# Single-input VectorE reductions interleaved with the one-hot batches of the first three node-tile pairs

A Trainium2 kernel in raw Bass, reviewed for correctness before it was run.

## The reference

~~~python
import numpy as np
import jax
import jax.numpy as jnp
def _softmax(x, axis=-1):
    return jax.nn.softmax(x, axis=axis)
def _gelu(x):
    return jax.nn.gelu(x, approximate=True)
def _silu(x):
    return jax.nn.silu(x)
def _sigmoid(x):
    return jax.nn.sigmoid(x)
def _layernorm(x, axis=-1, eps=1e-05):
    m = jnp.mean(x, axis=axis, keepdims=True)
    v = jnp.var(x, axis=axis, keepdims=True)
    return (x - m) / jnp.sqrt(v + eps)
def _scatter_add(tgt, idx, src, axis=0):
    return tgt.at[idx].add(src)
def _segment_sum(src, seg, n):
    return jax.ops.segment_sum(src, seg, n)
kernel_name = 'mk_gnn_preln_d1_gnn_r8_1a4c0d'
def setup_inputs(seed: int=0):
    np.random.seed(seed)
    _w = jnp.asarray
    def _rec_inputs():
        import jax
        import jax.numpy as jnp
        _gk = jax.random.key(seed)
        x = -0.0005121 + 1.001 * jax.random.normal(jax.random.fold_in(_gk, 1), (6250, 64), jnp.float32)
        _s = jax.random.randint(jax.random.fold_in(_gk, 2), (100000,), 0, 6250, jnp.int32)
        _d = jax.random.randint(jax.random.fold_in(_gk, 3), (100000,), 0, 6250, jnp.int32)
        _loop = jnp.arange(6250, dtype=jnp.int32)
        src = jnp.concatenate([_s, _d, _loop])
        dst = jnp.concatenate([_d, _s, _loop])
        _o = jnp.argsort(dst, stable=True)
        src = src[_o]
        dst = dst[_o]
        edge_attr_64 = -8.16379e-05 + 0.999858 * jax.random.normal(jax.random.fold_in(_gk, 12), (206250, 64), jnp.float32)
        return (x, src, dst, edge_attr_64)
    x, src, dst, edge_attr_64 = _rec_inputs()
    def _L0_gnn_setup():
        import jax, jax.numpy as jnp
        import numpy as np
        N_NODES = 6250
        N_EDGES = 200000
        HID = 64
        key = jax.random.key(seed)
        ks = jax.random.split(key, 8)
        node_feat = jax.random.normal(ks[0], (N_NODES, HID), dtype=jnp.float32)
        edge_feat = jax.random.normal(ks[1], (N_EDGES, HID), dtype=jnp.float32)
        src = jax.random.randint(ks[2], (N_EDGES,), 0, N_NODES, dtype=jnp.int32)
        dst = jax.random.randint(ks[3], (N_EDGES,), 0, N_NODES, dtype=jnp.int32)
        s1 = 1.0 / np.sqrt(HID)
        s2 = 1.0 / np.sqrt(2 * HID)
        W1 = jax.random.uniform(ks[4], (HID, 2 * HID), jnp.float32, -s1, s1)
        b1 = jax.random.uniform(ks[5], (2 * HID,), jnp.float32, -s1, s1)
        W2 = jax.random.uniform(ks[6], (2 * HID, HID), jnp.float32, -s2, s2)
        b2 = jax.random.uniform(ks[7], (HID,), jnp.float32, -s2, s2)
        return {'node_feat': node_feat, 'edge_feat': edge_feat, 'src': src, 'dst': dst, 'W1': W1, 'b1': b1, 'W2': W2, 'b2': b2}
    _L0_gnn_all = _L0_gnn_setup()
    _L0_gnn_in = {k: v for k, v in _L0_gnn_all.items() if k in ('W1', 'b1', 'W2', 'b2')}
    del _L0_gnn_all
    return {'x': x, 'src': src, 'dst': dst, 'edge_attr_64': edge_attr_64, 'L0_gnn_W1': _L0_gnn_in['W1'], 'L0_gnn_b1': _L0_gnn_in['b1'], 'L0_gnn_W2': _L0_gnn_in['W2'], 'L0_gnn_b2': _L0_gnn_in['b2']}
def reference(x, src, dst, edge_attr_64, L0_gnn_W1, L0_gnn_b1, L0_gnn_W2, L0_gnn_b2):
    import jax
    import jax.numpy as jnp
    def _L0_gnn_ref(node_feat, edge_feat, src, dst, W1, b1, W2, b2):
        import jax, jax.numpy as jnp
        import numpy as np
        N_NODES = 6250
        N_EDGES = 200000
        HID = 64
        msg = node_feat[src] + edge_feat
        agg = jax.ops.segment_sum(msg, dst, num_segments=node_feat.shape[0])
        h = jax.nn.relu(agg @ W1 + b1)
        return h @ W2 + b2
    h = jnp.maximum(_layernorm(x, axis=-1), 0.0)
    x = x + _L0_gnn_ref(h, edge_attr_64, src, dst, L0_gnn_W1, L0_gnn_b1, L0_gnn_W2, L0_gnn_b2)
    return x
_drawn_inputs = setup_inputs
def setup_inputs(seed=0):
    import zlib
    import numpy as np
    out = dict(_drawn_inputs(seed))
    spreads = {}
    factors = {'L0_gnn_b1': 7.07, 'L0_gnn_b2': 3.761}
    for name, (base, spread) in spreads.items():
        noise = np.random.default_rng([zlib.crc32(name.encode()), seed]).standard_normal(out[name].shape)
        drawn = base * np.exp(spread * noise) if base else spread * noise
        out[name] = jnp.asarray(drawn.astype(out[name].dtype))
    for name, factor in factors.items():
        out[name] = (out[name] * factor).astype(out[name].dtype)
    return out
~~~

## The kernel before

This version passed the check below.

Parts that the change does not touch are left out, as marked.

~~~python
import numpy as np
import concourse.bass as bass
from concourse import mybir
from contextlib import ExitStack
def build_gnn_layer(nc, x, src, dst, edge, w1, b1, w2, b2, out):
    f32, i32, bf16 = mybir.dt.float32, mybir.dt.int32, mybir.dt.bfloat16
    ALU = mybir.AluOpType
    ACT = mybir.ActivationFunctionType
    AX = mybir.AxisListType
    P = 128
    N, F = x.shape
    E = dst.shape[0]
    HID = w1.shape[1]
    EPS = 1e-5
    NT = -(-N // P)
    NLAST = N - (NT - 1) * P
    SLOTS = 64
    LAST = NT // 2
    DTS = LAST + 1
    HALF = 56
    assert NT % 2 == 1 and 2 * HALF >= NLAST and HALF % 8 == 0
    ROWP, STEP = 125, 66
    PER = E // ROWP
    PR = PER // STEP
    ROWS = ROWP * PR
    assert ROWS * STEP == E
    ROWS_16, LAST_16 = 112, 96
    CK, KK, W = 18, 2, 24
    CHUNK = P * KK
    RANGE = CK * CHUNK
    SLOT_EDGES = 4
    PIECE = 3
    PIECES = CK // PIECE
    TILES_E = CK * KK
    BATCH = 26
    ROUNDS, STEPS = 5, 15
    HI = 50
    FAR_NODE = -1.0
    LO_SHIFT, LO_BIT, HI_BITS = 9, 0x80, 0x40000000
    LO_STEP = 1 << LO_SHIFT
    BATCHES = [[26, 26, 26, 25, 25], [19, 19, 18]]
    assert sum(BATCHES[0]) == P and sum(BATCHES[1]) == HALF and max(BATCHES[0]) == BATCH
    def batches_of(j):
        return len(BATCHES[j // LAST])
# ... lines 45 to 51 left out
        return 3 * batches_of(j)
    def step_index(j, u):
        return STEPS * j + u
    def step_pairs(j, u):
        pairs = batch_pairs(j, u // 3)
        cuts = [-(-pairs * k // 3) for k in range(4)]
        return cuts[u % 3], cuts[u % 3 + 1]
    def counted_after(n):
        j = min(n // ROUNDS, LAST)
        return step_index(j, 3 * (n - ROUNDS * j) + 2) + 1
    def tiles_in(j):
        return 2 if j < LAST else 1
    def share(number, first, last, turn):
        if not first <= turn <= last:
            return range(0)
        n, t = last - first + 1, turn - first
        return range(number * t // n, number * (t + 1) // n)
    h_dram = nc.dram_tensor("h_rows", (P * NT, F), f32, kind="Internal").ap()
    comb_dram = nc.dram_tensor("comb_rows", (E + SLOTS, 2), i32, kind="Internal").ap()
    ctx = ExitStack()
    with ctx:
        def sb(name, shape, dt=f32):
            return ctx.enter_context(nc.sbuf_tensor(name, shape, dt))
        def ps(name, shape, dt=f32):
            return ctx.enter_context(nc.psum_tensor(name, shape, dt))
        def sem(name):
            return ctx.enter_context(nc.semaphore(name))
        x_sb = sb("x_sb", [P, NT, F])
        h_sb = sb("h_sb", [P, NT, F])
        h_parts = sb("h_parts", [P, NT, 3, F], bf16)
        counts = [sb(f"counts{b}", [P, NT, 2 * P], bf16) for b in range(2)]
        arena = [counts[b][:, :, :].rearrange("p s q -> p (s q)") for b in range(2)]
        edges = [sb(f"edges{b}", [P, CK, KK * F]) for b in range(SLOT_EDGES)]
        e_hot = [sb(f"e_hot{b}", [P, TILES_E, W]) for b in range(2)]
        lo_hot = [sb(f"lo_hot{b}", [P, BATCH, P], bf16) for b in range(2)]
        hi_hot = [sb(f"hi_hot{b}", [P, BATCH, HI], bf16) for b in range(2)]
        dst_sb = sb("dst_sb", [ROWP, PER + 1], i32)
        comb_sb = arena[0][0:ROWP, 0:4 * PER]
        src_sb = lo_hot[1][:, :, :].rearrange("p i w -> p (i w)")[0:ROWP, 0:2 * PER].bitcast(i32)
        a_eq = arena[0][0:ROWP, 4 * PER:4 * PER + PR * HI]
        assert 4 * PER + PR * HI <= NT * 2 * P and 2 * PER <= BATCH * P
        sq_sb = arena[1][:, 0:2 * NT * F].bitcast(f32).rearrange("p (t f) -> p t f", f=F)
        l_hot = arena[1][0:ROWP, 2 * NT * F:2 * NT * F + PR * P]
        a_lt = arena[1][0:ROWP, 2 * NT * F + PR * P:2 * NT * F + PR * (P + HI)]
        assert 2 * NT * F + PR * (P + HI) <= NT * 2 * P
        agg = arena[0].bitcast(f32)
        comb_words = comb_sb.bitcast(i32).rearrange("p (e q) -> p e q", q=2)[:, :, 0]
        lo_words = e_hot[0][:, :, :].rearrange("p i w -> p (i w)")[:, 0:P].bitcast(i32)
        comb_nodes = comb_sb.bitcast(f32).rearrange("p (e q) -> p e q", q=2)[:, :, 1]
        rest_sb = sq_sb
        def tops(ap):
            return ap[:, :, :].rearrange("p t f -> p (t f)").bitcast(bf16).rearrange("p (t f q) -> p t f q", t=NT, q=2)[:, :, :, 1]
        out_of_order = h_sb[0:ROWP, :, :].rearrange("p t f -> p (t f)")[:, 0:PER]
        first_a = sb("first_a", [ROWP, PR], i32)
        first_b = sb("first_b", [ROWP, PR], i32)
        first_af = sb("first_af", [ROWP, PR, 2], bf16)
        first_bf = sb("first_bf", [ROWP, PR, 2], bf16)
        row_i = sb("row_i", [P, NT], i32)
        row_base = sb("row_base", [P, NT])
        rp_f = sb("rp_f", [P, NT + 1])
        cnt = [sb(f"cnt{b}", [P, 2]) for b in range(2)]
        node_f = sb("node_f", [P, NT + 1])
        g2 = [sb(f"g2_{b}", [P, 2, STEP], i32) for b in range(2)]
        below = [sb(f"below{b}", [P, 2, STEP], bf16) for b in range(2)]
        ell_idx = [sb(f"ell_idx{b}", [P, 2], i32) for b in range(2)]
        ell = [sb(f"ell{b}", [P, 2, SLOTS, 2], i32) for b in range(2)]
        hi_m = [sb(f"hi_m{b}", [P, 2 * SLOTS], bf16) for b in range(2)]
        codes = [sb(f"codes{b}", [P, 2, P, 2], bf16) for b in range(2)]
        r0_f = sb("r0_f", [1, NT])
        r0_i = sb("r0_i", [1, NT], i32)
        dst_rows = [sb(f"dst_rows{b}", [2 * CK, CHUNK], i32) for b in range(2)]
        rel_rows = [sb(f"rel_rows{b}", [2 * CK, CHUNK]) for b in range(2)]
        tile_base = sb("tile_base", [2 * CK, 1])
        rel_sb = [sb(f"rel_sb{b}", [P, 2, CK, KK]) for b in range(2)]
        pad_sb = sb("pad_sb", [SLOTS, 2])
        low_row = sb("low_row", [P, 2, CK])
        win_tab = sb("win_tab", [P, 2, CK, W])
        iota_lo = sb("iota_lo", [P, P], bf16)
        iota_hi = sb("iota_hi", [P, HI], bf16)
        lo_table = sb("lo_table", [P, P], bf16)
        hi_table = sb("hi_table", [P, HI], bf16)
        iota_w = sb("iota_w", [P, W])
        iota_p = sb("iota_p", [P, 1])
        low_raw = sb("low_raw", [P, 20])
        ones = sb("ones", [P, 2 * P])
        ones_b = sb("ones_b", [P, P], bf16)
        wide = sb("wide", [P, 2 * P])
        ident = wide[:, P - 1:2 * P - 1]
        next_a, next_b = wide[:, P:2 * P], wide[:, 0:P]
        ident_b = sb("ident_b", [P, P], bf16)
        mean = sb("mean", [P, NT])
        var = sb("var", [P, NT])
        std = sb("std", [P, NT])
        rstd = sb("rstd", [P, NT])
        eps_col = sb("eps_col", [P, 1])
        w1_sb = sb("w1_sb", [2 * F, HID])
        w2_sb = sb("w2_sb", [HID, F])
        b1_col = sb("b1_col", [HID, 1])
        b2_all = sb("b2_all", [P, F])
        agg_sb = sb("agg_sb", [P, 2 * P])
        hid_sb = sb("hid_sb", [P, 2 * P])
        o_sb = [sb(f"o_sb{b}", [P, 2, F]) for b in range(2)]
        far_w = sb("far_w", [P, 6])
        far_t = sb("far_t", [P, 6])
        far_d = sb("far_d", [P, 3, NT])
        far_c = sb("far_c", [P, 2, 2, CK])
        worst = sb("worst", [P, 1])
        flag_f = sb("flag_f", [1, 1])
        flag_i = sb("flag_i", [1, 1], i32)
        g_dst = sb("g_dst", [P, 1], i32)
        g_src = sb("g_src", [P, 1], i32)
        g_rel = sb("g_rel", [P, 1])
        g_far = sb("g_far", [P, 1])
        g_hot = e_hot[0][:, :, :].rearrange("p i w -> p (i w)")[:, 0:P]
        g_msg = e_hot[1][:, :, :].rearrange("p i w -> p (i w)")[:, 0:2 * F].rearrange("p (m f) -> p m f", m=2)
        count_ps = [ps(f"count_ps{b}", [P, 2, 512]) for b in range(3)]
        sum_ps = [ps(f"sum_ps{b}", [P, 512]) for b in range(2)]
        def hid_ps(f):
            return sum_ps[f % 2][:, 0:2 * P]
        def out_ps(f):
            return sum_ps[f % 2][:, 2 * P:2 * P + 2 * F]
        def codes_ps(j):
            return sum_ps[(j + 1) % 2][:, 3 * P:4 * P].bitcast(bf16)
        def rel_ps(j):
            return sum_ps[j % 2][:, 0:KK * 2 * CK]
        row_ps = sum_ps[0][:, 0:NT]
        shift_ps = sum_ps[LAST % 2][:, 260:261]
        next_ps = sum_ps[LAST % 2][:, 264:264 + NT]
        base_ps = sum_ps[LAST % 2][:, 320:320 + NT]
        worst_ps = sum_ps[(LAST + 1) % 2][:, 3 * P:4 * P]
        SLICES = 4
        CUTS = [NT * s // SLICES for s in range(SLICES + 1)]
        ACT_SLICES = 2
        dst_in, next_in, w_in = sem("dst_in"), sem("next_in"), sem("w_in")
        src_in = sem("src_in")
        x_zero = sem("x_zero")
        x_in = [sem(f"x_in{s}") for s in range(SLICES)]
        const_made, pool_step, dve_step = sem("const_made"), sem("pool_step"), sem("dve_step")
        comb_made, comb_out = sem("comb_made"), sem("comb_out")
        first_made, rows_found, rows_made_idx = sem("first_made"), sem("rows_found"), sem("rows_made_idx")
        mean_made, centered, mean_sub, squared, var_made, std_made = (
            sem("mean_made"), sem("centered"), sem("mean_sub"), sem("squared"), sem("var_made"), sem("std_made"))
        h_made, h_out, part_made, rest_made = sem("h_made"), sem("h_out"), sem("part_made"), sem("rest_made")
        rest_in_parts = sem("rest_in_parts")
        bias_added = sem("bias_added")
        rows_in = [sem("rows_in0"), sem("rows_in1")]
        below_made, cnt_made, rp_made = sem("below_made"), sem("cnt_made"), sem("rp_made")
        shifted, shift_made = sem("shifted"), sem("shift_made")
        idx_made, r0_set, r0_made = sem("idx_made"), sem("r0_set"), sem("r0_made")
        ell_in = [sem("ell_in0"), sem("ell_in1")]
        matched, turned, codes_made = sem("matched"), sem("turned"), sem("codes_made")
        hots_made, counted, copied = sem("hots_made"), sem("counted"), sem("copied")
        dst_rows_in = [sem("dst_rows_in0"), sem("dst_rows_in1")]
        rel_made, rel_turned, rel_copied, e_hots = sem("rel_made"), sem("rel_turned"), sem("rel_copied"), sem("e_hots")
        edges_in = [sem(f"edges_in{b}") for b in range(SLOT_EDGES)]
        edges_done, sums_done = sem("edges_done"), sem("sums_done")
        agg_copied, hid_made, relu_made = sem("agg_copied"), sem("hid_made"), sem("relu_made")
        rows_made, rows_added = sem("rows_made"), sem("rows_added")
        rows_out = [sem("rows_out0"), sem("rows_out1")]
        far_found, far_read, worst_made, worst_turned, flag_made = (
            sem("far_found"), sem("far_read"), sem("worst_made"), sem("worst_turned"), sem("flag_made"))
        def bc(ap, shape):
            return ap.to_broadcast(shape)
        with nc.Block() as block:
            def x_slice_dmas(s):
                return (CUTS[s] < NT - 1) + 2 * (CUTS[s + 1] == NT)
            row_groups = [slice(0, ROWS_16), slice(ROWS_16, ROWP)]
            last_groups = [slice(0, LAST_16), slice(LAST_16, NLAST)]
            def edge_rows(ap):
                return ap[0:E].rearrange("(p e) -> p e", p=ROWP)
            @block.sync
            def _(sp):
                for rows in row_groups:
                    sp.dma_start(dst_sb[rows, 0:PER], edge_rows(dst)[rows, :]).then_inc(dst_in, 16)
                for rows in row_groups:
                    sp.dma_start(src_sb[rows, :], edge_rows(src)[rows, :]).then_inc(src_in, 16)
                for s in range(SLICES):
                    lo, hi = CUTS[s], CUTS[s + 1]
                    full = min(hi, NT - 1)
                    sp.dma_start(x_sb[:, lo:full, :],
                                 x[lo * P:full * P, :].rearrange("(t p) f -> p t f", p=P)).then_inc(x_in[s], 16)
# ... lines 233 to 393 left out
            def _(pool):
# ... lines 395 to 414 left out
                table(iota_p[:, :], [[0, 1]], 0, 1)
                table(iota_w[:, :], [[1, W]], 0)
                table(low_raw[:, :], [[31, 5], [8, 4]], -8)
                chain(table(node_f[:, :], [[P, NT + 1]], 0, 1))
# ... lines 419 to 423 left out
                def edge_tables():
                    last_shift = float(NLAST - (31 * 4 + 16))
                    nc.gpsimd.tensor_scalar(tile_base[:, :], iota_p[0:2 * CK, :], float(CK), None, ALU.is_ge)
                    nc.gpsimd.tensor_scalar(low_row[:, 0, :], low_raw[:, 0:CK], 0.0, float(P - W), ALU.max, ALU.min)
                    chain(nc.gpsimd.tensor_scalar(low_row[:, 1, :], low_raw[:, 0:CK], last_shift, 0.0, ALU.add, ALU.max))
                    nc.gpsimd.tensor_scalar(tile_base[:, :], tile_base[:, :], float(P), None, ALU.mult)
                    chain(nc.gpsimd.tensor_scalar(low_row[:, 1, :], low_row[:, 1, :], float(P - W), None, ALU.min))
                    for v in range(2):
                        last = nc.gpsimd.tensor_tensor(
                            win_tab[:, v, :, :],
                            bc(iota_w[:, :].rearrange("p (o w) -> p o w", o=1), [P, CK, W]),
                            bc(low_row[:, v, :].rearrange("p (c o) -> p c o", o=1), [P, CK, W]), ALU.add)
                    chain(last)
# ... lines 437 to 503 left out
            def _(dve):
# ... lines 505 to 512 left out
                def sum_features(s):
                    at = slice(CUTS[s], CUTS[s + 1])
                    dve.wait_ge(x_in[s], 16 * x_slice_dmas(s))
                    chain(nc.vector.tensor_reduce(mean[:, at], x_sb[:, at, :], AX.X, ALU.add))
                def negative_mean(s):
                    at = slice(CUTS[s], CUTS[s + 1])
# ... lines 519 to 525 left out
                def variance(s):
                    at = slice(CUTS[s], CUTS[s + 1])
                    dve.wait_ge(squared, s + 1)
                    nc.vector.tensor_reduce(var[:, at], sq_sb[:, at, :], AX.X, ALU.add).then_inc(var_made, 1)
                def reciprocal_root():
                    dve.wait_ge(std_made, 1)
                    chain(nc.vector.reciprocal(rstd[:, :], std[:, :]))
                def normalize(first, last):
                    for s in range(first, last):
                        part = h_sb[:, CUTS[s]:CUTS[s + 1], :]
                        nc.vector.scalar_tensor_tensor(out=part, in0=part, scalar=0.0, in1=per_node(rstd, s),
                                                       op0=ALU.max, op1=ALU.mult).then_inc(h_made, 1)
                def find_rows():
                    dve.wait_ge(dst_in, 32)
                    firsts = dst_sb[:, 0:PER:STEP]
                    nc.vector.tensor_scalar(first_a[:, :], firsts, 7, None, ALU.logical_shift_right)
                    chain(nc.vector.tensor_scalar(first_b[:, :], firsts, P - 1, None, ALU.bitwise_and))
                    for values, source in ((first_af, first_a), (first_bf, first_b)):
                        last = nc.vector.tensor_copy(values[:, :, :],
                                                     bc(source[:, :].rearrange("p (k o) -> p k o", o=1), [ROWP, PR, 2]))
                    chain(last)
                    dve.wait_ge(const_made, 1)
                    def against(out_ap, table_ap, values, width, op):
                        return nc.vector.tensor_tensor(
                            out_ap.rearrange("p (k w t) -> p k w t", w=width // 2, t=2),
                            bc(table_ap.rearrange("p (o w t) -> p o w t", o=1, t=2), [ROWP, PR, width // 2, 2]),
                            bc(values[:, :, :].rearrange("p k (o t) -> p k o t", o=1), [ROWP, PR, width // 2, 2]), op)
                    against(l_hot, iota_lo[0:ROWP, :], first_bf, P, ALU.is_gt)
                    against(a_eq, iota_lo[0:ROWP, 0:HI], first_af, HI, ALU.is_equal)
                    against(a_lt, iota_lo[0:ROWP, 0:HI], first_af, HI, ALU.is_gt).then_inc(first_made, 1)
                def pack_src():
                    dve.wait_ge(src_in, 32)
                    nc.vector.tensor_scalar(comb_words, src_sb, LO_SHIFT, HI_BITS + LO_BIT, ALU.logical_shift_left,
                                            ALU.bitwise_or).then_inc(comb_made, 1)
                def take_rows():
                    dve.wait_ge(rows_found, 1)
                    chain(nc.vector.tensor_scalar(row_base[:, :], row_ps, -1.0, 0.0, ALU.add, ALU.max))
                    nc.vector.tensor_copy(row_i[:, :], row_base[:, :]).then_inc(rows_made_idx, 1)
                    dve.wait_ge(rows_made_idx, 1)
                    chain(nc.vector.tensor_scalar(row_base[:, :], row_base[:, :], float(STEP), None, ALU.mult))
                def find_below(j):
                    n = tiles_in(j)
                    dve.wait_ge(rows_in[j % 2], 32 * (j // 2) + 16 * n)
                    nodes = node_f[:, 2 * j:2 * j + n].rearrange("p (h o) -> p h o", o=1)
                    nc.vector.tensor_tensor(below[j % 2][:, 0:n, :], g2[j % 2][:, 0:n, :],
                                            bc(nodes, [P, n, STEP]), ALU.is_lt).then_inc(below_made, 1)
                def count_below(j):
                    n = tiles_in(j)
                    find_below(j)
                    dve.wait_ge(below_made, j + 1)
                    nc.vector.tensor_reduce(cnt[j % 2][:, 0:n], below[j % 2][:, 0:n, :], AX.X, ALU.add).then_inc(cnt_made, 1)
                def rest_of_h():
                    dve.wait_ge(h_made, SLICES)
                    nc.vector.tensor_tensor(rest_sb, h_sb[:, :, :], tops(h_sb), ALU.subtract).then_inc(rest_made, 1)
                def rest_of_rest():
                    dve.wait_ge(rest_made, 1)
                    nc.vector.tensor_tensor(h_parts[:, :, 2, :], rest_sb, tops(rest_sb), ALU.subtract
                                            ).then_inc(rest_in_parts, 1)
                def set_pointers(j):
                    n = tiles_in(j)
                    dve.wait_ge(cnt_made, j + 1)
                    nc.vector.tensor_tensor(ell_idx[j % 2][:, 0:n], cnt[j % 2][:, 0:n], row_base[:, 2 * j:2 * j + n],
                                            ALU.add).then_inc(idx_made, 1)
                    nc.vector.tensor_tensor(rp_f[:, 2 * j:2 * j + n], cnt[j % 2][:, 0:n], row_base[:, 2 * j:2 * j + n],
                                            ALU.add).then_inc(rp_made, 1)
                def match(j):
                    dve.wait_ge(ell_in[j % 2], 32 * (j // 2 + 1))
                    if j >= 2:
                        dve.wait_ge(turned, j - 1)
                    words = ell[j % 2][:, :, :, :].rearrange("p h s w -> p (h s w)")
                    nodes, his = words.bitcast(f32)[:, 1::2], words.bitcast(bf16)[:, 1::4]
                    for h in range(2):
                        at = slice(h * SLOTS, (h + 1) * SLOTS)
                        col = 2 * j + h
                        last = nc.vector.scalar_tensor_tensor(out=hi_m[j % 2][:, at], in0=nodes[:, at],
                                                              scalar=node_f[:, col:col + 1], in1=his[:, at],
                                                              op0=ALU.not_equal, op1=ALU.add)
                    last.then_inc(matched, 1)
                def hots(j, b):
                    n = batch_index(j, b)
                    pairs = batch_pairs(j, b)
                    first = batch_first(j, b)
                    dve.wait_ge(codes_made, j + 1)
                    if n >= 2:
                        dve.wait_ge(counted, counted_after(n - 2))
                    def one(out_ap, table_ap, which, width):
                        return nc.vector.tensor_tensor(
                            out_ap.rearrange("p i (a t) -> p i a t", t=2),
                            bc(table_ap.rearrange("p (o a t) -> p o a t", o=1, t=2), [P, pairs, width // 2, 2]),
                            bc(codes[j % 2][:, which, first:first + pairs, :].rearrange("p i (o t) -> p i o t", o=1),
                               [P, pairs, width // 2, 2]), ALU.is_equal)
                    one(lo_hot[n % 2][:, 0:pairs, :], lo_table[:, :], 0, P)
                    one(hi_hot[n % 2][:, 0:pairs, :], hi_table[:, :], 1, HI).then_inc(hots_made, 1)
                def edge_hots(m, h):
                    dve.wait_ge(rel_copied, m + 1)
                    t = 2 * m + h
                    if m >= 1:
                        dve.wait_ge(edges_done, t - 1)
                    nc.vector.tensor_tensor(
                        e_hot[h][:, :, :].rearrange("p (c k) w -> p c k w", k=KK),
                        bc(win_tab[:, m // LAST, :, :].rearrange("p c (o w) -> p c o w", o=1), [P, CK, KK, W]),
                        bc(rel_sb[m % 2][:, h, :, :].rearrange("p c (k o) -> p c k o", o=1), [P, CK, KK, W]),
                        ALU.is_equal).then_inc(e_hots, 1)
                def add_rows(f):
                    n = tiles_in(f)
                    dve.wait_ge(rows_made, f + 1)
                    dve.wait_ge(bias_added, f + 1)
                    if f >= 2:
                        dve.wait_ge(rows_out[f % 2], 16 * (f // 2))
                    nc.vector.tensor_tensor(o_sb[f % 2][:, 0:n, :],
                                            out_ps(f)[:, 0:n * F].rearrange("p (h f) -> p h f", f=F),
                                            x_sb[:, 2 * f:2 * f + n, :], ALU.add).then_inc(rows_added, 1)
                def limits():
                    nc.vector.memset(far_t[:, 0:1], float(SLOTS))
                    nc.vector.memset(far_t[:, 5:6], 0.0)
                    for v in range(2):
                        nc.vector.tensor_scalar(far_c[:, v, 0, :], low_row[:, v, :], float(W - 1), iota_p[:, 0:1],
                                                ALU.add, ALU.is_lt)
                        last = nc.vector.tensor_scalar(far_c[:, v, 1, :], low_row[:, v, :], iota_p[:, 0:1], None, ALU.is_le)
                    chain(last)
                    chain(nc.vector.tensor_reduce(far_t[:, 1:5], far_c[:, :, :, :], AX.X, ALU.add))
                    nc.vector.tensor_scalar(far_t[:, 1:5:2], far_t[:, 1:5:2], -float(CHUNK), None, ALU.mult)
                    chain(nc.vector.tensor_scalar(far_t[:, 2:5:2], far_t[:, 2:5:2], float(CHUNK), None, ALU.mult))
                def how_far():
                    dve.wait_ge(far_found, 1)
                    nc.vector.tensor_tensor(far_d[:, 0, :], next_ps, rp_f[:, 0:NT], ALU.subtract)
                    chain(nc.vector.tensor_tensor(far_d[:, 1, :], base_ps, rp_f[:, 0:NT], ALU.subtract))
                    dve.sem_inc(far_read, 1)
                    dve.wait_ge(h_out, 16)
                    dve.wait_ge(next_in, 32)
                    nc.vector.memset(far_w[:, :], 0.0)
                    chain(nc.vector.tensor_tensor(out_of_order, dst_sb[:, 0:PER], dst_sb[:, 1:PER + 1], ALU.is_gt))
                    nc.vector.tensor_reduce(far_w[0:ROWP, 5:6], out_of_order, AX.X, ALU.max)
                    chain(nc.vector.tensor_tensor(far_d[:, 2, :], far_d[:, 0, :], far_d[:, 1, :], ALU.subtract))
                    nc.vector.tensor_reduce(far_w[:, 0:1], far_d[:, 0, :], AX.X, ALU.max)
                    nc.vector.tensor_reduce(far_w[:, 1:3], far_d[:, 1:3, 0:NT - 1], AX.X, ALU.max)
                    chain(nc.vector.tensor_copy(far_w[:, 3:5], far_d[:, 1:3, NT - 1]))
                    chain(nc.vector.tensor_tensor(far_w[:, :], far_w[:, :], far_t[:, :], ALU.subtract))
                    nc.vector.tensor_reduce(worst[:, :], far_w[:, :], AX.X, ALU.max).then_inc(worst_made, 1)
                def make_flag():
                    dve.wait_ge(worst_turned, 1)
                    chain(nc.vector.tensor_reduce(flag_f[:, :], worst_ps[0:1, :], AX.X, ALU.max))
                    chain(nc.vector.tensor_scalar(flag_f[:, :], flag_f[:, :], 0.0, 1.0, ALU.max, ALU.min))
                    nc.vector.tensor_copy(flag_i[:, :], flag_f[:, :]).then_inc(flag_made, 1)
                nc.vector.memset(x_sb[:, NT - 1, :], 0.0).then_inc(x_zero, 1)
                nc.vector.memset(eps_col[:, :], EPS)
                find_rows()
                pack_src()
                sum_features(0)
                take_rows()
                negative_mean(0).then_inc(mean_made, 1)
                sum_features(1)
                negative_mean(1).then_inc(mean_made, 1)
                for s in range(ACT_SLICES, SLICES):
                    subtract_mean(s)
                variance(0)
                count_below(0)
                set_pointers(0)
                for s in range(1, SLICES):
                    variance(s)
                count_below(1)
                set_pointers(1)
                reciprocal_root()
                normalize(0, ACT_SLICES)
                match(0)
                normalize(ACT_SLICES, SLICES)
                dve.wait_ge(const_made, 3)
                for j in range(DTS):
                    for b in range(batches_of(j)):
                        hots(j, b)
                        if j == 0 and b == 0:
                            rest_of_h()
                        if j == 0 and b == 2:
                            rest_of_rest()
                        if b == 0 and j >= 1:
                            edge_hots(j - 1, 0)
                        if b == 1 and j >= 1:
                            edge_hots(j - 1, 1)
                        if b == 2 and j + 1 < DTS:
                            match(j + 1)
                        if b == min(3, batches_of(j) - 1) and j >= 2:
                            add_rows(j - 2)
                        if b == 4 and j == LAST - 2:
                            dve.wait_ge(shifted, 1)
                            nc.vector.tensor_copy(ell_idx[LAST % 2][0:HALF, 1:2], shift_ps[0:HALF, :]).then_inc(shift_made, 1)
                        if b == (1 if j + 2 < LAST else 0) and j + 2 < DTS:
                            count_below(j + 2)
                        if b == (2 if j + 2 < LAST else 1) and j + 2 < DTS:
                            set_pointers(j + 2)
                edge_hots(DTS - 1, 0)
                limits()
                how_far()
                add_rows(DTS - 2)
                make_flag()
                add_rows(DTS - 1)
            @block.tensor
            def _(pe):
                pe.wait_ge(first_made, 1)
                for k in range(PR):
                    nc.tensor.matmul(row_ps, l_hot[:, k * P:(k + 1) * P], a_eq[:, k * HI:k * HI + NT],
                                     start=(k == 0), stop=False, skip_group_check=True)
                for k in range(PR):
                    last = nc.tensor.matmul(row_ps, ones_b[0:ROWP, :], a_lt[:, k * HI:k * HI + NT],
                                            start=False, stop=(k == PR - 1), skip_group_check=True)
                last.then_inc(rows_found, 1)
                pe.wait_ge(const_made, 2)
                def turn_codes(j):
                    pe.wait_ge(matched, j + 1)
                    if j >= 1:
                        pe.wait_ge(codes_made, j)
                    if j >= 3:
                        pe.wait_ge(rows_added, j - 2)
                    los = ell[j % 2][:, :, :, :].rearrange("p h s w -> p (h s w)").bitcast(bf16)[:, 0::4]
                    nc.tensor.transpose(codes_ps(j)[:, 0:P], los, ident_b[:, :])
                    nc.tensor.transpose(codes_ps(j)[:, P:2 * P], hi_m[j % 2][:, :], ident_b[:, :]).then_inc(turned, 1)
                def turn_rel(j):
                    n = tiles_in(j) * CK
                    pe.wait_ge(rel_made, j + 1)
                    if j >= 1:
                        pe.wait_ge(rel_copied, j)
                    if j >= 2:
                        pe.wait_ge(rows_added, j - 1)
                    for k in range(KK):
                        last = nc.tensor.transpose(rel_ps(j)[:, k * 2 * CK:k * 2 * CK + n],
                                                   rel_rows[j % 2][0:n, k:CHUNK:KK], ident[0:n, 0:n])
                    last.then_inc(rel_turned, 1)
                def count(j, u):
                    g = step_index(j, u)
                    n = batch_index(j, u // 3)
                    if u % 3 == 0:
                        pe.wait_ge(hots_made, n + 1)
                    if g >= 3:
                        pe.wait_ge(copied, g - 2)
                    a, b = step_pairs(j, u)
                    for i in range(b - a):
                        for h in range(2):
                            rows = slice(h * SLOTS, (h + 1) * SLOTS)
                            last = nc.tensor.matmul(count_ps[u % 3][:, h, i * NT:(i + 1) * NT],
                                                    lo_hot[n % 2][rows, a + i, :], hi_hot[n % 2][rows, a + i, 0:NT],
                                                    start=True, stop=True)
                    last.then_inc(counted, 1)
                def sum_cols(m):
                    return 2 * P if m < LAST else 2 * HALF
                parts = h_parts[:, :, :, :].rearrange("p s a f -> p s (a f)")
                def high_sums(m, his):
                    cols = sum_cols(m)
                    for s in his:
                        nc.tensor.matmul(sum_ps[m % 2][:, 0:cols], parts[:, s, 0:2 * F],
                                         counts[m % 2][:, s, 0:cols], start=(s == 0), stop=False,
                                         skip_group_check=True)
                def low_sums(m, his):
                    cols = sum_cols(m)
                    for s in his:
                        half = slice(s % 2 * F, s % 2 * F + F)
                        last = nc.tensor.matmul(sum_ps[m % 2][half, 0:cols], parts[:, s, 2 * F:3 * F],
                                                counts[m % 2][:, s, 0:cols], start=False, stop=False,
                                                skip_group_check=True)
                    return last
                def edge_sums(m, h, tiles):
                    t = 2 * m + h
                    for i in tiles:
# ... lines 787 to 797 left out
                raw = [31 * (c // 4) + 8 * (c % 4) - 8 for c in range(CK)]
                lows = [[min(max(r, 0), P - W) for r in raw],
                        [min(max(r + NLAST - (31 * 4 + 16), 0), P - W) for r in raw]]
                def hidden(f):
                    cols = 2 * P if f < LAST else 2 * HALF
# ... lines 803 to 814 left out
                HIGH = [0, 20, 20, 40, 40, 49]
                LOW = [0, 0, 5, 5, 17, 49]
# ... lines 817 to 880 left out
        G_TILES = E // P
        G_TWICE = (G_TILES + 1) * P - E
# ... lines 883 to 999 left out
def kernel(**inputs):
# ... lines 1001 to 1005 left out
    for name in names:
        a = np.ascontiguousarray(inputs[name])
        arrays[f"in_{name}"] = a
        args.append(nc.dram_tensor(f"in_{name}", a.shape, mybir.dt.from_np(a.dtype), kind="ExternalInput").ap())
    args.append(nc.dram_tensor("out_0", inputs["x"].shape, mybir.dt.float32, kind="ExternalOutput").ap())
# ... lines 1011 to 1013 left out
~~~

## The change

During the first three trips of the main VectorE loop, each batch of two-input one-hot comparisons is followed by a short reduction that reads a single SBUF tensor. A VectorE instruction with two SBUF inputs holds the read interface shared with GpSimd. The small `one_input` reduction therefore gives GpSimd's row work a gap to run in. The reduction takes the constant `iota_w` and writes a dedicated [P, 1] buffer, `spare`, that nothing reads, so the layer's results should not change.

~~~diff
--- before.py
+++ after.py
@@ -138,8 +138,9 @@
         wide = sb("wide", [P, 2 * P])
         ident = wide[:, P - 1:2 * P - 1]
         next_a, next_b = wide[:, P:2 * P], wide[:, 0:P]
         ident_b = sb("ident_b", [P, P], bf16)
+        spare = sb("spare", [P, 1])
         mean = sb("mean", [P, NT])
         var = sb("var", [P, NT])
         std = sb("std", [P, NT])
         rstd = sb("rstd", [P, NT])
@@ -615,8 +616,10 @@
                             bc(codes[j % 2][:, which, first:first + pairs, :].rearrange("p i (o t) -> p i o t", o=1),
                                [P, pairs, width // 2, 2]), ALU.is_equal)
                     one(lo_hot[n % 2][:, 0:pairs, :], lo_table[:, :], 0, P)
                     one(hi_hot[n % 2][:, 0:pairs, :], hi_table[:, :], 1, HI).then_inc(hots_made, 1)
+                def one_input():
+                    nc.vector.tensor_reduce(spare[:, :], iota_w[:, :], AX.X, ALU.max)
                 def edge_hots(m, h):
                     dve.wait_ge(rel_copied, m + 1)
                     t = 2 * m + h
                     if m >= 1:
@@ -692,8 +695,10 @@
                 dve.wait_ge(const_made, 3)
                 for j in range(DTS):
                     for b in range(batches_of(j)):
                         hots(j, b)
+                        if j < 3:
+                            one_input()
                         if j == 0 and b == 0:
                             rest_of_h()
                         if j == 0 and b == 2:
                             rest_of_rest()
~~~

## The check

The check is the build for the chip, then a run in the instruction-level simulator with its race detector on. The run must end, and the outputs must be finite and agree with the reference within bounds. The ways it can end:

A. it passes
B. a data race: two accesses to the same memory (SBUF, PSUM or DRAM) that nothing orders, a PSUM bank conflict among them
C. a semaphore race: a wait that different increments can meet, or an increment or clear that is not ordered with a wait and can change what the wait sees
D. deadlock or hang: instructions wait on each other for ever, whether the build finds the cycle, the simulator stops, or the run times out
E. NaN or inf turns up in an output or on the way
F. wrong values: finite, but they differ from the reference by more than the check allows
G. a read of memory that was never written or still holds another tile's data, or an access out of bounds
H. the build refuses the kernel: no space, an operand or instruction that the hardware rules do not allow, or a check of the builder such as low-precision accumulation
I. the chip stops the program with an error

## The review, before the run

The change adds one SBUF tensor and one VectorE instruction. The instruction is issued after `hots(j, b)` while `j < 3`, so it runs 3 × 5 = 15 times. The GpSimd motive agrees with the Trainium skill's SBUF page: a VectorE op with two SBUF inputs contends with GpSimd reads, and one with a single input, outside the 2-port perf modes, does not.

**Space.** `spare` costs 4 bytes per partition. The declared SBUF tensors sum to roughly 188 KB per partition, against about 208 KiB usable. The largest are `counts` at 50,176, `edges` at 36,864, `h_parts` at 18,816 and `lo_hot` at 13,312. It fits.

**Operands.** `tensor_reduce(spare[:, :], iota_w[:, :], AX.X, ALU.max)` has the same form as the existing reduction into `worst`. It is fp32 to fp32, [128, 24] to [128, 1], both starting at partition 0. No PSUM and no low-precision accumulation is involved.

**The read of `iota_w`.** GpSimd fills it in `table(iota_w[:, :], [[1, W]], 0)`, before `chain(table(node_f...))`. VectorE already reads `node_f` in `count_below(0)`, so whatever orders that read also covers the earlier `iota_w`. No later write to `iota_w` is visible. Uninitialised data and NaN are unlikely.

**Semaphore counts.** `one_input` neither increments nor waits. `hots_made`, `counted`, `codes_made`, `below_made` and `cnt_made` keep their totals. No wait can become unreachable.

**Values.** Nothing reads `spare`, so every output is computed as before.

**The writes to `spare`.** This is the place that deserves the least trust. It is one buffer, written 15 times, with no `chain` and no rotation. Ordering one write before the next needs a VectorE wait between them that depends on the completion of the first reduction, or of a later VectorE instruction.

- j = 0, b = 0 to b = 1: after the first reduction, `rest_of_h` waits on `h_made`, which `normalize` raised earlier. `hots(0, 1)` waits on `codes_made >= 1`, already met by the previous `hots`. With n = 1 it has no `counted` wait. Nothing covers the first reduction.
- b = 1 to b = 2: `count_below(2)` increments `below_made` after the reduction and then waits for it. This pair is ordered.
- b = 2 to b = 3: `rest_of_rest` waits on `rest_made`, raised back at b = 0. `match(1)` waits on `ell_in`, whose pointers were made before the loop. `set_pointers(2)` waits on `cnt_made >= 3`, from an instruction before this reduction. `hots(0, 3)` waits on `counted_after(1)`, which needs only `hots_made` = 2. Nothing covers it.
- b = 3 to b = 4: `hots(0, 4)` waits on `counted_after(2)`, which needs only `hots_made` = 3, raised before the b = 3 reduction.

So several write-after-write pairs on the same bytes have only VectorE program order between them. The `counted` wait lags by two batches, so it cannot cover the reduction one batch back.

Whether program order suffices depends on the detector. The Trainium skill's VectorE page says the drain between operations is not a data-visibility fence. The existing code treats same-engine hazards as needing semaphores. `take_rows` has `tensor_copy(row_i, row_base).then_inc(rows_made_idx, 1)` and at once `dve.wait_ge(rows_made_idx, 1)`, before it rewrites `row_base`. That wait protects a mere write-after-read on the same engine. `how_far` likewise places a `chain` between `memset(far_w)` and the partial rewrites of `far_w`. In the code shown, no other VectorE buffer is rewritten without such a path. The PE accumulations into `row_ps` do run without waits, but in-order accumulation is what PSUM is for and says little about VectorE.

The case for passing is that VectorE is a strict FIFO, the rewritten value is always 23.0, and nothing reads it. A detector that accepts same-engine write order would let it through. A detector that works on ordering alone ignores both the equal values and the lack of readers.

Chances: A 0.33, B 0.60, C 0.01, D 0.02, E 0.005, F 0.01, G 0.01, H 0.01, I 0.005.

Forecast: B.

## The result

The version failed with a data race.

~~~text
RaceCondition: Single-core race (core 0)
WRITE(spare) without proper synchronization with prior op WRITE(spare) which is DVE instruction #45, but this WRITE is only synchronized with DVE instructions through #42.
Prior Instruction I-4593 : DVE TensorReduce out=[dt.float32@spare_set:[[1, 128], [1, 1]]] in=[dt.float32@iota_w_set:[[24, 128], [1, 24]]] op=AluOpType.max axis=AxisListType.X 
Current Instruction I-4599 : DVE TensorReduce out=[dt.float32@spare_set:[[1, 128], [1, 1]]] in=[dt.float32@iota_w_set:[[24, 128], [1, 24]]] op=AluOpType.max axis=AxisListType.X 
~~~

## The repair

A later version passed the same check. Against the failing version:

~~~diff
--- before.py
+++ after.py
@@ -133,19 +133,19 @@
         iota_w = sb("iota_w", [P, W])
         iota_p = sb("iota_p", [P, 1])
         low_raw = sb("low_raw", [P, 20])
         ones = sb("ones", [P, 2 * P])
         ones_b = sb("ones_b", [P, P], bf16)
         wide = sb("wide", [P, 2 * P])
         ident = wide[:, P - 1:2 * P - 1]
         next_a, next_b = wide[:, P:2 * P], wide[:, 0:P]
         ident_b = sb("ident_b", [P, P], bf16)
-        spare = sb("spare", [P, 1])
+        unread = sb("unread", [P, 3 * ROUNDS])
         mean = sb("mean", [P, NT])
         var = sb("var", [P, NT])
         std = sb("std", [P, NT])
         rstd = sb("rstd", [P, NT])
         eps_col = sb("eps_col", [P, 1])
         w1_sb = sb("w1_sb", [2 * F, HID])
         w2_sb = sb("w2_sb", [HID, F])
         b1_col = sb("b1_col", [HID, 1])
         b2_all = sb("b2_all", [P, F])
@@ -611,20 +611,20 @@
                         dve.wait_ge(counted, counted_after(n - 2))
                     def one(out_ap, table_ap, which, width):
                         return nc.vector.tensor_tensor(
                             out_ap.rearrange("p i (a t) -> p i a t", t=2),
                             bc(table_ap.rearrange("p (o a t) -> p o a t", o=1, t=2), [P, pairs, width // 2, 2]),
                             bc(codes[j % 2][:, which, first:first + pairs, :].rearrange("p i (o t) -> p i o t", o=1),
                                [P, pairs, width // 2, 2]), ALU.is_equal)
                     one(lo_hot[n % 2][:, 0:pairs, :], lo_table[:, :], 0, P)
                     one(hi_hot[n % 2][:, 0:pairs, :], hi_table[:, :], 1, HI).then_inc(hots_made, 1)
-                def one_input():
-                    nc.vector.tensor_reduce(spare[:, :], iota_w[:, :], AX.X, ALU.max)
+                def one_input(n):
+                    nc.vector.tensor_reduce(unread[:, n:n + 1], iota_w[:, :], AX.X, ALU.max)
                 def edge_hots(m, h):
                     dve.wait_ge(rel_copied, m + 1)
                     t = 2 * m + h
                     if m >= 1:
                         dve.wait_ge(edges_done, t - 1)
                     nc.vector.tensor_tensor(
                         e_hot[h][:, :, :].rearrange("p (c k) w -> p c k w", k=KK),
                         bc(win_tab[:, m // LAST, :, :].rearrange("p c (o w) -> p c o w", o=1), [P, CK, KK, W]),
                         bc(rel_sb[m % 2][:, h, :, :].rearrange("p c (k o) -> p c k o", o=1), [P, CK, KK, W]),
@@ -690,20 +690,20 @@
                 set_pointers(1)
                 reciprocal_root()
                 normalize(0, ACT_SLICES)
                 match(0)
                 normalize(ACT_SLICES, SLICES)
                 dve.wait_ge(const_made, 3)
                 for j in range(DTS):
                     for b in range(batches_of(j)):
                         hots(j, b)
-                        if j < 3:
-                            one_input()
+                        if j < 3 and b in ((1, 3, 4), (0, 2, 3), (0, 2, 3))[j]:
+                            one_input(batch_index(j, b))
                         if j == 0 and b == 0:
                             rest_of_h()
                         if j == 0 and b == 2:
                             rest_of_rest()
                         if b == 0 and j >= 1:
                             edge_hots(j - 1, 0)
                         if b == 1 and j >= 1:
                             edge_hots(j - 1, 1)
                         if b == 2 and j + 1 < DTS:
~~~

## Why

**The fault.** `spare` is one [P, 1] buffer, and `nc.vector.tensor_reduce(spare[:, :], iota_w[:, :], AX.X, ALU.max)` writes all of it on every call. The guard `if j < 3:` issues it in 15 batches. It carries no increment and no `chain`. Two calls are therefore ordered only if VectorE, between them, waits on a semaphore that the first reduction or a later VectorE instruction must have satisfied. Program order on the engine alone did not satisfy this detector.

**Which pair.** Count the compute instructions of the VectorE block from 1. The two memsets are #1 and #2, `find_rows` adds seven, `pack_src` one, `sum_features(0)` one, `take_rows` three, and the next three calls one each. That reaches #17. The bodies of `negative_mean` and `subtract_mean` are left out above; at one instruction for each call of the first and three for each of the two calls of the second, it reaches #23.

`variance(0)`, `count_below(0)`, `set_pointers(0)`, three more variances, `count_below(1)`, `set_pointers(1)` and `reciprocal_root` end at #36. `normalize(0, ACT_SLICES)`, `match(0)` and `normalize(ACT_SLICES, SLICES)` end at #42. The two compares of `hots(0, 0)` are #43 and #44, and the first reduction is #45.

The next wait of use is `dve.wait_ge(h_made, SLICES)` in `rest_of_h`. The last increment it needs comes from the last `normalize`, #42. That is exactly "only synchronized with DVE instructions through #42". `hots(0, 1)` then waits for `codes_made`, already met at b = 0, and has no `counted` wait because n = 1. The second reduction follows.

The ids agree. From I-4593 to I-4599 are six steps: a wait and the subtraction of `rest_of_h`, a wait and two compares of `hots(0, 1)`, and the reduction. This assumes one id per wait. The pair is j = 0, b = 0 against j = 0, b = 1.

**The repair.** `unread = sb("unread", [P, 3 * ROUNDS])` has 15 columns, and `one_input(batch_index(j, b))` gives each call its own column. `batch_index` is left out, but `counted_after` splits n by `ROUNDS`, which fits 5j + b, from 0 to 14. No byte is then written twice, so no wait is needed. This removes the hazard itself; it does not hide it.

The filter `b in ((1, 3, 4), (0, 2, 3), (0, 2, 3))[j]` cuts 15 calls to 9 and drops the reported pair. It is not the cure. With the single column it would leave j = 0, b = 3 and b = 4. Between those come only the waits of `hots(0, 4)`, on `codes_made` and on `counted_after(2)`, and neither depends on the reduction of b = 3. By the detector's rule that pair would still be a race (not run).

**Not settled.** The tool printed one pair, so the other unordered pairs follow from the code only. The new columns without the filter, and the filter without the new columns, were not run. The count to #45 rests on the assumed lengths of `negative_mean` and `subtract_mean`.

## On a chip

No harm to the outputs is to be expected: the code shown has no reader of `spare`, and every call reduces the same `iota_w`, so the order in which the writes land does not matter. The Trainium skill's VectorE page reports stale same-engine reads after writes without a semaphore, so a reused buffer that something read could do harm. It gives no measurement of write after write.

## The review in hindsight

The review was right, and its first listed pair is the one that the tool's numbers point to. The deciding step was to ask what each wait between two calls depends on: "`rest_of_h` waits on `h_made`, which `normalize` raised earlier", and no `counted` wait with n = 1. It also separated a pair that is ordered, through `below_made`, from those that are not. That shows the test was whether a wait depends on the reduction, not whether any wait is present.

It took its evidence on the detector from the code before the change, which could suggest the answer but not settle it. `take_rows` waits on its own increment before it rewrites `row_base`, and `how_far` has a `chain` between the memset of `far_w` and the partial rewrites. It was right to discount equal values and the lack of readers. The 0.33 left on a pass was the cost of not knowing whether same-engine write order is accepted. The pairs with j = 1 and j = 2 were not walked, but one unordered pair was enough.

## What to carry to other kernels

When an instruction is added to a loop with a fixed output buffer, treat the buffer as shared state even if nothing reads it: each trip's write must be ordered after the last trip's write. In hand-synchronised VectorE code, program order did not satisfy the race detector. A wait helps only if meeting it requires the earlier write, or a later compute instruction of that engine, to have completed. For throwaway output, a separate column per call keeps these writes off each other's bytes; check that nothing else uses the columns.
